# A change to a kernel

A Trainium2 kernel in raw Bass. Each change is traced through the code before it is run; then its result is given, and at the end why.

## The inputs

The reference program's inputs, by name, type and shape:

~~~text
x: float32 [100000, 64]
src: int32 [50000]
dst: int32 [50000]
edge_attr_16: float32 [50000, 16]
L0_gnn_W_l: float32 [64, 64]
L0_gnn_b_l: float32 [64]
L0_gnn_W_r: float32 [64, 64]
L0_gnn_b_r: float32 [64]
L0_gnn_W_e: float32 [16, 64]
L0_gnn_att: float32 [4, 16]
L0_gnn_bias: float32 [64]
L0_gnn_gamma: float32 [64]
L0_gnn_beta: float32 [64]
L1_gnn_W: float32 [64, 64]
L1_gnn_b: float32 [64]
~~~

## The kernel

This version passes the check below. Parts that the changes do not touch are left out, as marked.

~~~python
from contextlib import ExitStack
import concourse.bass as bass
from concourse import mybir
F32 = mybir.dt.float32
I32 = mybir.dt.int32
U32 = mybir.dt.uint32
ALU = mybir.AluOpType
ACT = mybir.ActivationFunctionType
AX_X = mybir.AxisListType.X
P = 128
N = 100000
E = 50000
D = 64
ED = 16
H = 4
C = D // H
TILES = 49
BLOCKS = -(-E // (P * TILES))
EP = BLOCKS * P * TILES
GROUP = 7
GROUPS = TILES // GROUP
ALLT = BLOCKS * TILES
CNT = D
DEN = D + 1
REC = D + 1 + H
ROW = D + 1
ROWS = 24
DVE_ROWS = 4
CHUNK = P * ROWS
CHUNKS = -(-N // CHUNK)
ZROWS = -(-N // (P * BLOCKS * GROUPS))
NT = P * ZROWS * BLOCKS * GROUPS
BIG = 1.0e30
SKIP = float(1 << 20)
LN_EPS = 1e-5
BN_EPS = 1e-5
SLOPE = 0.2
RSQRT_MAGIC = float(0x5F3759DF)
def build(nc, x, src, dst, ea, W_l, b_l, W_r, b_r, W_e, att, bias, gamma, beta, W2, b2, agg, x1t, out):
    ctx = ExitStack()
    with ctx:
        def sb(name, shape, dt=F32):
            return ctx.enter_context(nc.sbuf_tensor(name, shape, dt))
        def psum(name, shape):
            return ctx.enter_context(nc.psum_tensor(name, shape, F32))
        def sem(name):
            return ctx.enter_context(nc.semaphore(name))
        waits_passed = sem("waits_passed")
        def wait_alone(eng, signal, count):
            eng.wait_ge(signal, count)
            eng.sem_inc(waits_passed, 1)
# ... lines 52 to 63 left out
        ones = sb("ones", [1, P])
        eps = sb("eps", [P, 1])
        w_h = sb("w_h", [P, 2 * D])
        w_ea = sb("w_ea", [GROUP * ED + 2, GROUP * 2 * D])
        w_2 = sb("w_2", [P, 2 * D])
        block_last = sb("block_last", [1, BLOCKS], I32)
        chunk_first = sb("chunk_first", [1, CHUNKS], I32)
        blocks_f = sb("blocks_f", [1, CHUNKS])
        blocks_needed = sb("blocks_needed", [1, CHUNKS], I32)
        att_b = sb("att_b", [P, D])
        b2_b = sb("b2_b", [P, D])
        bn_b = sb("bn_b", [P, D])
        b_rows = sb("b_rows", [1, 512])
        stat_sum = sb("stat_sum", [1, 2 * D])
        ea_in = [sb(f"ea_in{s}", [P, GROUP * ED + 2]) for s in range(2)]
        ea_t = sb("ea_t", [GROUP * ED + 2, P])
        stats = sb("stats", [P, 2 * GROUP, 6])
        small = [sb(f"small{j}", [P, 7, 2 * GROUP]) for j in range(3)]
        small = [small[g % 2] for g in range(GROUPS - 1)] + [small[2]]
# ... lines 83 to 89 left out
        statd = sb("statd", [P, ROWS, 6])
        nw = [sb(f"nw{s}", [P, 8, ROWS]) for s in range(2)]
        work = sb("work", [P, 8 * ROWS * ROW + 3 * ROWS * D])
        def pieces(sizes, at=0):
            views = []
            for n in sizes:
                views.append(work[:, at:at + n])
                at += n
            return views
        dense = pieces([ROWS * ROW] * 8 + [ROWS * D] * 3)
        xd, ad, od, hd, sT = dense[0:3], dense[3:6], dense[6:8], dense[8:10], dense[10]
        vecs, bn, bn_ab = (sT[0:1, a * D:b * D].rearrange("p (j c) -> p j c", c=D) for a, b in ((0, 3), (3, 11), (11, 13)))
        edge_sizes = [2 * GROUP * D] * (GROUPS + 2) + [GROUP * P, GROUP * D, TILES * D] + [TILES * H] * 5 + \
            [3 * TILES * H, H * (TILES + 1), TILES]
        edge = pieces(edge_sizes)
        zero = work[:, sum(edge_sizes):sum(edge_sizes) + ZROWS * ROW]
        dst_i, prev_i, next_i = (v.bitcast(I32) for v in pieces([ALLT] * 3))
        block_in = work[0:1, 3 * ALLT:3 * ALLT + CHUNKS * BLOCKS].rearrange("p (m k) -> p m k", k=BLOCKS)
        xg = edge[0:GROUPS]
        edge = edge[GROUPS - 3:]
        sq = edge[3].rearrange("p (t c) -> p t c", c=D)
        hn, hT = edge[4], edge[5]
        zs = edge[6].rearrange("p (t c) -> p t c", c=D)
# ... lines 113 to 119 left out
        ps_z = psum("ps_z", [P, 1536])
        ps_e = psum("ps_e", [P, 512])
        ps_c = psum("ps_c", [P, 512])
        ps_o = [ps_t[0:1, 1024:1024 + D], ps_z[0:1, 1024:1024 + D]]
        def t3(ap, c):
            return ap.rearrange("p (t c) -> p t c", c=c)
        def rows_of(ap):
            return t3(ap, ROW)[:, :, 0:D]
        def over_c(ap, n):
            return ap.unsqueeze(len(ap.shape)).to_broadcast(list(ap.shape) + [n])
        def over_r(ap, n):
            return ap.unsqueeze(1).to_broadcast([ap.shape[0], n] + list(ap.shape[1:]))
        edges_in = sem("edges_in")
# ... lines 133 to 137 left out
        with nc.Block() as block:
            @block.sync
            def _(sp):
                def per_edge(ap):
                    return ap.rearrange("(k p t) -> p k t", p=P, t=TILES)
                def tile3(t):
                    return t[:, 0:ALLT].rearrange("p (k t) -> p k t", t=TILES)
                sp.dma_start(tile3(dst_i), per_edge(dst[1:1 + EP])).then_inc(edges_in, 16)
                sp.dma_start(tile3(prev_i), per_edge(dst[0:EP])).then_inc(edges_in, 16)
                sp.dma_start(tile3(next_i), per_edge(dst[2:2 + EP])).then_inc(edges_in, 16)
                sp.dma_start(tile3(src_i), per_edge(src)).then_inc(edges_in, 16)
                every = dst[1:1 + EP].rearrange("(k r) -> k r", r=P * TILES)
                sp.dma_start(block_last[:, :], every[:, P * TILES - 1:P * TILES].rearrange("k o -> o k"),
                             allow_slow_non_contiguous=True).then_inc(edges_in, 16)
            @block.scalar
            def _(act):
                act.wait_ge(cleared, 4)
                act.dma_start(w_h[0:D, 0:D], W_l).then_inc(weights_in, 16)
                act.dma_start(w_h[0:D, D:2 * D], W_l).then_inc(weights_in, 16)
                act.dma_start(w_h[D:2 * D, D:2 * D], W_r).then_inc(weights_in, 16)
                for j in range(GROUP):
                    act.dma_start(w_ea[j * ED:(j + 1) * ED, j * 2 * D + D:(j + 1) * 2 * D], W_e).then_inc(weights_in, 16)
                k0 = GROUP * ED
                for j in range(GROUP):
                    act.dma_start(w_ea[k0:k0 + 1, j * 2 * D:j * 2 * D + D], b_l.unsqueeze(0)).then_inc(weights_in, 16)
                    act.dma_start(w_ea[k0:k0 + 1, j * 2 * D + D:(j + 1) * 2 * D], b_l.unsqueeze(0)).then_inc(weights_in, 16)
                    act.dma_start(w_ea[k0 + 1:k0 + 2, j * 2 * D + D:(j + 1) * 2 * D], b_r.unsqueeze(0)).then_inc(weights_in, 16)
                act.dma_start(w_2[0:D, 0:D], W2).then_inc(weights_in, 16)
                act.dma_start(w_2[D:2 * D, D:2 * D], W2).then_inc(weights_in, 16)
                act.dma_start(att_b[:, :], att.rearrange("h c -> (h c)").partition_broadcast(P)).then_inc(weights_in, 16)
                act.dma_start(b2_b[:, :], b2.partition_broadcast(P)).then_inc(weights_in, 16)
                act.wait_ge(weights_in, 16 * (3 + GROUP + 3 * GROUP + 4))
            @block.gpsimd
            def _(pool):
                pool.memset(ident[:, :], 0.0).then_inc(ident_zero, 1)
                pool.wait_ge(ident_zero, 1)
                pool.affine_select(out=ident[:, :], in_=ident[:, :], compare_op=ALU.not_equal, fill=1.0,
                                   base=0, pattern=[[-1, P]], channel_multiplier=1).then_inc(ident_zero, 1)
                pool.iota(chunk_first[:, :], pattern=[[-CHUNK, CHUNKS]], base=(CHUNKS - 1) * CHUNK,
                          channel_multiplier=0).then_inc(chunks_known, 1)
                pool.wait_ge(chunks_known, 1)
                pool.memset(chunk_first[:, 0:1], N - CHUNK).then_inc(chunks_known, 1)
                pool.wait_ge(ident_zero, 2)
            @block.vector
            def _(dve):
                dve.memset(zero, 0.0).then_inc(cleared, 1)
                dve.memset(w_h[:, :], 0.0).then_inc(cleared, 1)
                dve.memset(w_ea[:, :], 0.0).then_inc(cleared, 1)
                dve.memset(w_2[:, :], 0.0).then_inc(cleared, 1)
                dve.memset(ones[:, :], 1.0)
                dve.memset(eps[:, :], LN_EPS)
                dve.memset(stat_sum[:, :], 0.0)
                dve.memset(run_m[:, :], -BIG)
                dve.memset(run_v[:, :], 0.0)
                for s in range(2):
                    dve.memset(ea_in[s][:, GROUP * ED:GROUP * ED + 2], 1.0)
                dve.memset(src_i[:, ALLT:ALLT + TILES], 0)
                dve.memset(dstg_i[:, ALLT:ALLT + TILES], 0)
                dve.wait_ge(edges_in, 80)
                dve.wait_ge(chunks_known, 2)
                dve.tensor_tensor(same[:, :], dst_i[:, :], prev_i[:, :], ALU.is_equal)
                dve.tensor_tensor(is_end[:, :], dst_i[:, :], next_i[:, :], ALU.not_equal)
                dve.tensor_tensor(block_in, over_r(block_last[:, :], CHUNKS),
                                  over_c(chunk_first[:, :], BLOCKS), ALU.is_ge)
                before = t3(prev_i[:, :], TILES)[:, :, 0]
                dve.tensor_tensor(t3(first[:, :], TILES), t3(dst_i[:, :], TILES), over_c(before, TILES), ALU.is_equal)
                dve.tensor_scalar(dstg_i[:, 0:ALLT], dst_i[:, :], float(N - 1), None, ALU.min)
                dve.drain()
                dve.reduce_sum(blocks_f[:, :], block_in, AX_X)
                dve.tensor_scalar(dis_dst[:, :], is_end[:, :], -SKIP, SKIP, ALU.mult, ALU.add)
                dve.drain()
                dve.tensor_copy(blocks_needed[:, :], blocks_f[:, :])
                dve.tensor_tensor(row_i[:, :], dst_i[:, :], dis_dst[:, :], ALU.add)
                dve.drain()
        def slot_use(k, g):
            return k * (GROUPS - GROUPS // 2) + g // 2 if g % 2 == 0 else k * (GROUPS // 2) + g // 2
        def norm_sums(dve, st, out, n):
            half = D // 2
            dve.tensor_tensor(out[:, 0, 0:n], st[:, 0:n, 1], st[:, 0:n, 4], ALU.add)
            dve.tensor_tensor(out[:, 1, 0:n], st[:, 0:n, 1], st[:, 0:n, 4], ALU.subtract)
            dve.tensor_tensor(out[:, 6, 0:n], st[:, 0:n, 2], st[:, 0:n, 5], ALU.add)
            dve.drain()
            dve.tensor_tensor(out[:, 1, 0:n], out[:, 1, 0:n], out[:, 1, 0:n], ALU.mult)
            dve.drain()
            return dve.scalar_tensor_tensor(out=out[:, 2, 0:n], in0=out[:, 1, 0:n], scalar=half / 2.0,
                                            in1=out[:, 6, 0:n], op0=ALU.mult, op1=ALU.add)
        def scan_over_partitions(dve, row, run, n, op0, op1, ps):
            dve.tensor_copy(row[0:n, :], ps[0:n, 0:2 * P])
            dve.tensor_copy(run[0:n, 0:1], run[0:n, P:P + 1])
            dve.drain()
            return dve.tensor_tensor_scan(run[0:n, 1:P + 1], row[0:n, P:2 * P], row[0:n, 0:P], run[0:n, 0:1], op0, op1)
# ... lines 229 to 250 left out
        sum_rows_t = sem("sum_rows_t")
        sum_run = sem("sum_run")
        sum_carry = sem("sum_carry")
        o_ready = sem("o_ready")
        o_squared = sem("o_squared")
        stats_psum = sem("stats_psum")
        def over_groups(eng, group, finish_block, before):
            def one_block(k, last):
                for g in range(1, GROUPS):
                    group(k, g)
                before(k, last)
                if not last:
                    group(k + 1, 0)
                finish_block(k)
            group(0, 0)
            with eng.Fori(0, BLOCKS - 1) as k:
                one_block(k, False)
            one_block(BLOCKS - 1, True)
        with nc.Block() as block:
            @block.sync
            def _(sp):
                ea_r = ea.rearrange("(k p t) c -> k p (t c)", p=P, t=TILES)
                with sp.Fori(0, BLOCKS) as k:
                    for g in range(GROUPS):
                        s, use = g % 2, slot_use(k, g)
                        sp.wait_ge(ea_turned[s], use + 1)
                        sp.dma_start(ea_in[s][:, 0:GROUP * ED],
                                     ea_r[bass.ds(k, 1), :, g * GROUP * ED:(g + 1) * GROUP * ED]
                                     .rearrange("k p c -> p (k c)")).then_inc(ea_landed[s], 16)
                        sp.dma_start(agg[bass.ds((k * GROUPS + g) * (P * ZROWS), P * ZROWS), :]
                                     .rearrange("(p r) c -> p (r c)", p=P), zero).then_inc(agg_zeroed, 16)
                sp.wait_ge(agg_zeroed, 16 * BLOCKS * GROUPS)
            @block.gpsimd
            def _(pool):
                with pool.Fori(0, BLOCKS) as k:
                    for g in range(GROUPS):
                        s = g
                        wait_alone(pool, idx_staged, k * GROUPS + (g + 1))
                        wait_alone(pool, xg_free[g], k + 1)
                        for t in range(GROUP):
                            for side in range(2):
                                a = (2 * t + side) * D
                                i = side * GROUP + t
                                pool.indirect_dma_start(
                                    xg[s][:, a:a + D], None, x,
                                    bass.IndirectOffsetOnAxis(ap=idx_stage[s][:, i:i + 1].bitcast(U32), axis=0),
                                    bounds_check=N - 1, oob_is_err=False).then_inc(gathered[s], 16)
            @block.scalar
            def _(act):
                def normalize(k, g):
                    s, n = g, k * GROUPS + (g + 1)
                    act.wait_ge(var_ready, n)
                    act.activation(small[g][:, 3, :], small[g][:, 2, :], ACT.Sqrt, bias=eps[:, :],
                                   scale=1.0 / D).then_inc(std_ready, 1)
                    act.wait_ge(scale_ready, n)
                    act.wait_ge(hT_psum, n)
# ... lines 307 to 324 left out
                def group(k, g):
                    normalize(k, g)
                    if g:
                        take_z(k, g - 1)
                    take_turned(k, g)
                def finish_block(k):
                    act.wait_ge(expo_in, k + 1)
                    act.activation(expo, expo, ACT.Exp).then_inc(expo_out, 1)
                    wait_alone(act, o_ready, k + 1)
                    act.activation(t3(wide, D), rec[:, bass.ds(k * TILES, TILES), 0:D], ACT.Square).then_inc(o_squared, 1)
                over_groups(act, group, finish_block, lambda k, last: take_z(k, GROUPS - 1))
            @block.tensor
# ... lines 337 to 382 left out
            def _(dve):
                def stage_indices(k, g):
                    a = k * TILES + g * GROUP
                    dve.tensor_copy(idx_stage[g][:, 0:GROUP], src_i[:, bass.ds(a, GROUP)])
                    dve.tensor_copy(idx_stage[g][:, GROUP:2 * GROUP], dstg_i[:, bass.ds(a, GROUP)]).then_inc(idx_staged, 1)
                def layer_norm(k, g):
                    s, n = g, k * GROUPS + (g + 1)
                    dve.wait_ge(gathered[g], (k + 1) * (2 * GROUP * 16))
                    stage_indices(k + 1, g)
                    for r in range(2 * GROUP):
                        dve.bn_stats(stats[:, r, :], xg[s][:, r * D:(r + 1) * D])
                    dve.drain()
                    norm_sums(dve, stats, small[g], 2 * GROUP).then_inc(var_ready, 1)
                    dve.wait_ge(std_ready, n)
                    dve.reciprocal(small[g][:, 4, :], small[g][:, 3, :])
                    dve.drain()
                    dve.scalar_tensor_tensor(out=small[g][:, 5, :], in0=small[g][:, 0, :], scalar=-0.5, in1=small[g][:, 4, :],
                                             op0=ALU.mult, op1=ALU.mult).then_inc(scale_ready, 1)
# ... lines 401 to 415 left out
                dve.sem_inc(z_ready, 1)
                def add_stats(k):
                    dve.wait_ge(stats_psum, k + 1)
                    for j in range(2):
                        part = stat_sum[:, j * D:(j + 1) * D]
                        dve.tensor_tensor(part, part, ps_o[j], ALU.add)
                def group(k, g):
                    if g == 1:
                        layer_norm(k, 1)
                    if 0 < g < GROUPS - 1:
                        layer_norm(k, g + 1)
                    if g:
                        logits(k, g - 1)
                def before_next(k, last):
                    if not last:
                        layer_norm(k + 1, 0)
                    logits(k, GROUPS - 1)
                def finish_block(k):
                    blk = bass.ds(k * TILES, TILES)
                    add_stats(k)
# ... lines 436 to 445 left out
                    dve.wait_ge(max_rows_t, k + 1)
                    scan_over_partitions(dve, row_m, run_m, H, ALU.add, ALU.max, ps_c).then_inc(max_run, 1)
                    dve.wait_ge(max_carry, k + 1)
                    dve.tensor_copy(mx[:, :, 0], ps_e[:, 0:H])
# ... lines 450 to 459 left out
                    dve.drain()
                    dve.tensor_scalar(expo, expo, 0.0, None, ALU.min).then_inc(expo_in, 1)
                    dve.wait_ge(expo_out, k + 1)
                    dve.tensor_tensor(rfac[:, :, :], expo[:, 0, :, :], over_r(same[:, blk], H), ALU.mult)
# ... lines 464 to 500 left out
                    dve.reciprocal(wide_d[:, :, :], wide_d[:, :, :])
                    dve.drain()
                    dve.tensor_tensor(heads, heads, over_c(wide_d[:, :, :], C), ALU.mult).then_inc(o_ready, 1)
                for j in range(2):
                    dve.memset(ps_o[j], 0.0)
                dve.drain()
                layer_norm(0, 0)
                over_groups(dve, group, finish_block, before_next)
                add_stats(BLOCKS)
                dve.drain()
        def chunk_at(ap, w, m):
            start = N - CHUNK if isinstance(m, int) and m == 0 else (CHUNKS - 1 - m) * CHUNK if isinstance(m, int) \
                else (CHUNKS - 1) * CHUNK - m * CHUNK
            return ap[bass.ds(start, CHUNK), :].rearrange("(p r) c -> p (r c)", p=P)
        def over_chunks(eng, step):
            def fixed(m):
                def at(lag):
                    c = m - lag
                    return (c, c % 2, c // 2, c % 3, c // 3) if 0 <= c < CHUNKS else None
                return at
            def looped(i, j):
                def at(lag):
                    c = j - lag
                    return (i * 6 + c, c % 2, i * 3 + c // 2, c % 3, i * 2 + c // 3)
                return at
            for m in range(3):
                step(fixed(m))
            assert (CHUNKS - 3) % 6 == 0
            with eng.Fori(0, (CHUNKS - 3) // 6) as i:
                for j in range(3, 9):
                    step(looped(i, j))
            for m in range(CHUNKS, CHUNKS + 2):
                step(fixed(m))
        def first_use(u):
            return isinstance(u, int) and u == 0
        def dense_sems(tag):
            return {n: [sem(f"{tag}_{n}{s}") for s in range(slots)]
                    for n, slots in (("landed", 3), ("free", 3), ("made", 2), ("stored", 2))}
        def dense_loads(sp, q, table, w, tiles, stored_blocks):
            def load(at):
                if at(0):
                    m, _, _, s, u = at(0)
                    sp.wait_ge(q["free"][s], u + 1)
                    sp.dma_start(tiles[s][:, 0:ROWS * w], chunk_at(table, w, m)).then_inc(q["landed"][s], 16)
                    sp.wait_ge(stored_blocks, sp.value_load(blocks_needed[0:1, bass.ds(m, 1)], min_val=1, max_val=BLOCKS))
                    sp.dma_start(ad[s], chunk_at(agg, ROW, m)).then_inc(q["landed"][s], 16)
            over_chunks(sp, load)
        def dense_store(eng, q, table, w, chunk):
            m, s, u, _, _ = chunk
            eng.wait_ge(q["made"][s], u + 1)
            eng.dma_start(chunk_at(table, w, m), od[s][:, 0:ROWS * w]).then_inc(q["stored"][s], 16)
            if first_use(u) and s == 0:
                eng.wait_ge(q["stored"][0], 16)
        def scatter_blocks(pool, stored, stored_blocks, block_ready=None):
            def finished(j):
                pool.wait_ge(stored[j % 2], 16 * TILES * (j // 2 + 1))
                pool.sem_inc(stored_blocks, 1)
            for j, k in enumerate(range(BLOCKS - 1, -1, -1)):
                if block_ready is not None:
                    pool.wait_ge(block_ready, j + 1)
                for t in range(TILES):
                    a = k * TILES + t
                    pool.indirect_dma_start(
                        agg, bass.IndirectOffsetOnAxis(ap=row_i[:, a:a + 1].bitcast(U32), axis=0),
                        rec[:, a, 0:ROW], None, bounds_check=N - 1, oob_is_err=False).then_inc(stored[j % 2], 16)
                    if j and t == 2:
                        finished(j - 1)
            finished(BLOCKS - 1)
        def row_stats(dve, tile, w, s):
            for r in range(ROWS):
                dve.bn_stats(statd[:, r, :], tile[:, r * w:r * w + D])
            dve.drain()
            return norm_sums(dve, statd, nw[s], ROWS)
        def normalize_rows(act, tile, w, s, rows):
            for r in rows:
                last = act.activation(hd[s][:, r * D:(r + 1) * D], tile[:, r * w:r * w + D], ACT.Relu,
                                      bias=nw[s][:, 5, r:r + 1], scale=nw[s][:, 4, r:r + 1])
            return last
        def scale_rows(dve, tile, w, s):
            for r in range(DVE_ROWS):
                dve.tensor_scalar(hd[s][:, r * D:(r + 1) * D], tile[:, r * w:r * w + D],
                                  nw[s][:, 4, r:r + 1], nw[s][:, 5, r:r + 1], ALU.mult, ALU.add)
        cnt_std = sem("cnt_std")
        bn_var = sem("bn_var")
        bn_std = sem("bn_std")
        bn_row = sem("bn_row")
        bn_psum = sem("bn_psum")
        o_stored = [sem(f"o_stored{j}") for j in range(2)]
        o_blocks = sem("o_blocks")
        o_scaled = sem("o_scaled")
        vecs_in = sem("vecs_in")
        vecs_copied = sem("vecs_copied")
        x1_sum = sem("x1_sum")
        x1_scale = sem("x1_scale")
        x1_h = sem("x1_h")
        x1_z = sem("x1_z")
        x1_gelu = sem("x1_gelu")
        q = dense_sems("x1")
        with nc.Block() as block:
            @block.gpsimd
            def _(pool):
                scatter_blocks(pool, o_stored, o_blocks, o_scaled)
            @block.sync
            def _(sp):
                for j, v in enumerate((bias, gamma, beta)):
                    sp.dma_start(vecs[:, j, :], v.unsqueeze(0)).then_inc(vecs_in, 16)
                dense_loads(sp, q, x, D, xd, o_blocks)
            @block.tensor
            def _(pe):
                pe.wait_ge(bn_row, 1)
                pe.matmul(ps_c[:, 0:2 * D], ones[:, :], bn_ab[:, :, :].rearrange("p j c -> p (j c)"),
                          start=True, stop=True).then_inc(bn_psum, 1)
                pe.wait_ge(vecs_copied, 1)
                def step(at):
                    if at(0):
                        m, s, _, _, _ = at(0)
                        pe.wait_ge(x1_gelu, m + 1)
                        for j in range(ROWS * D // 512):
                            pe.matmul(ps_z[:, j * 512:(j + 1) * 512], ones[:, :], b_rows[:, :], start=True, stop=False)
                        pe.wait_ge(x1_z, m + 1)
                        for j in range(ROWS * D // 512):
                            last = pe.matmul(ps_z[:, j * 512:(j + 1) * 512], ident[:, :], hd[s][:, j * 512:(j + 1) * 512],
                                             start=False, stop=True)
                        last.then_inc(x1_sum, 1)
                over_chunks(pe, step)
            @block.scalar
            def _(act):
                act.sem_inc(x1_gelu, 1)
                act.wait_ge(bn_var, 1)
                act.activation(bn[:, 4, :], bn[:, 1, :], ACT.Sqrt, bias=eps[0:1, :], scale=1.0).then_inc(bn_std, 1)
                act.activation(dis_dst[:, :], rec[:, :, CNT], ACT.Copy, bias=1.0, scale=1.0)
                act.drain()
                act.activation(dis_dst[:, :], dis_dst[:, :], ACT.Sqrt).then_inc(cnt_std, 1)
                def step(at):
                    if at(0):
                        m, s, _, s3, _ = at(0)
                        act.wait_ge(x1_scale, m + 1)
                        normalize_rows(act, xd[s3], D, s, range(0, ROWS // 2))
                    if at(1):
                        m, s, _, _, _ = at(1)
                        act.wait_ge(x1_sum, m + 1)
                        act.activation(hd[s], ps_z[:, :], ACT.Gelu).then_inc(x1_gelu, 1)
                    if at(0):
                        m, s, _, s3, _ = at(0)
                        normalize_rows(act, xd[s3], D, s, range(ROWS // 2, ROWS)).then_inc(x1_h, 1)
                    if at(2):
                        dense_store(act, q, x1t, ROW, at(2))
                over_chunks(act, step)
                for s in range(2):
                    act.wait_ge(q["stored"][s], 16 * ((CHUNKS + 1 - s) // 2))
            @block.vector
            def _(dve):
# ... lines 653 to 667 left out
                dve.drain()
                dve.tensor_tensor(bn[:, 7, :], bn[:, 6, :], bn_ab[:, 0, :], ALU.mult)
                dve.drain()
                dve.tensor_tensor(bn_ab[:, 1, :], bn[:, 7, :], vecs[:, 2, :], ALU.add).then_inc(bn_row, 1)
                dve.wait_ge(bn_psum, 1)
                dve.tensor_copy(bn_b[:, :], ps_c[:, 0:D])
                dve.tensor_copy(t3(b_rows[:, :], D), over_r(bn_ab[:, 1, :], 512 // D))
                dve.wait_ge(cnt_std, 1)
                dve.reciprocal(dis_dst[:, :], dis_dst[:, :])
                dve.drain().then_inc(vecs_copied, 1)
                dve.tensor_scalar(rec[:, :, CNT], dis_dst[:, :], -1.0, None, ALU.add)
                for j in range(BLOCKS - 1, -1, -1):
                    part = rec[:, j * TILES:(j + 1) * TILES, 0:D]
                    dve.tensor_tensor(part, part, over_r(bn_b[:, :], TILES), ALU.mult).then_inc(o_scaled, 1)
                dve.drain()
                def sums(chunk):
                    m, s, _, s3, u3 = chunk
                    dve.wait_ge(q["landed"][s3], (u3 + 1) * 32)
                    row_stats(dve, xd[s3], D, s)
                def scale_shift(chunk):
                    m, s, _, s3, u3 = chunk
                    v, y, t = nw[s][:, 3, :], nw[s][:, 4, :], nw[s][:, 6, :]
                    dve.drain()
                    dve.tensor_scalar(v, nw[s][:, 2, :], 1.0 / D, LN_EPS, ALU.mult, ALU.add)
                    dve.drain()
                    dve.tensor_scalar(t.bitcast(I32), v.bitcast(I32), 1, None, ALU.arith_shift_right)
                    dve.drain()
                    dve.tensor_scalar(y.bitcast(I32), t.bitcast(I32), -1.0, RSQRT_MAGIC, ALU.mult, ALU.add)
                    dve.drain()
                    for _ in range(3):
                        dve.scalar_tensor_tensor(out=t, in0=y, scalar=-0.5, in1=y, op0=ALU.mult, op1=ALU.mult)
                        dve.drain()
                        dve.tensor_tensor(t, t, v, ALU.mult)
                        dve.drain()
                        dve.scalar_tensor_tensor(out=y, in0=t, scalar=1.5, in1=y, op0=ALU.add, op1=ALU.mult)
                        dve.drain()
                    dve.scalar_tensor_tensor(out=nw[s][:, 5, :], in0=nw[s][:, 0, :], scalar=-0.5,
                                             in1=y, op0=ALU.mult, op1=ALU.mult).then_inc(x1_scale, 1)
                def add_h(chunk):
                    m, s, _, s3, _ = chunk
                    dve.wait_ge(x1_h, m + 1)
                    dve.tensor_tensor(t3(hd[s], D), t3(hd[s], D), rows_of(ad[s3]), ALU.add).then_inc(x1_z, 1)
                def add_x(chunk):
                    m, s, u, s3, _ = chunk
                    if not first_use(u):
                        dve.wait_ge(q["stored"][s], u * 16)
                    dve.tensor_scalar(t3(od[s], ROW)[:, :, D], t3(ad[s3], ROW)[:, :, CNT], 1.0, None, ALU.add)
                    dve.wait_ge(x1_gelu, m + 2)
                    dve.tensor_tensor(rows_of(od[s]), t3(xd[s3][:, 0:ROWS * D], D), t3(hd[s], D), ALU.add)
                    dve.drain().then_inc(q["made"][s], 1)
                    dve.drain().then_inc(q["free"][s3], 1)
                def step(at):
                    if at(0):
                        sums(at(0))
                    if at(2):
                        add_x(at(2))
                    if at(0):
                        scale_shift(at(0))
                    if at(1):
                        add_h(at(1))
                for s in range(3):
                    dve.sem_inc(q["free"][s], 1)
# ... lines 730 to 741 left out
        with nc.Block() as block:
            @block.gpsimd
            def _(pool):
                with pool.Fori(0, BLOCKS) as k:
                    for g in range(GROUPS):
                        s = g
                        wait_alone(pool, idx2_staged, k * GROUPS + (g + 1))
                        wait_alone(pool, x1g_free[g], k + 1)
                        for t in range(GROUP):
                            pool.indirect_dma_start(
                                xg[s][:, t * ROW:(t + 1) * ROW], None, x1t,
                                bass.IndirectOffsetOnAxis(ap=idx_stage[s][:, t:t + 1].bitcast(U32), axis=0),
                                bounds_check=N - 1, oob_is_err=False).then_inc(gathered2[s], 16)
            @block.scalar
            def _(act):
                with act.Fori(0, BLOCKS) as k:
                    for g in range(GROUPS):
                        s, n = g, k * GROUPS + (g + 1)
                        act.wait_ge(var2_ready, n)
                        act.activation(small[g][:, 3, 0:GROUP], small[g][:, 2, 0:GROUP], ACT.Sqrt, bias=eps[:, :],
                                       scale=1.0 / D).then_inc(std2_ready, 1)
                        wait_alone(act, scale2_ready, n)
                        for r in range(GROUP):
                            last = act.activation(rec[:, bass.ds(k * TILES + (g * GROUP + r), 1), 0:D]
                                                  .rearrange("p t c -> p (t c)"), xg[s][:, r * ROW:r * ROW + D], ACT.Relu,
                                                  bias=small[g][:, 5, r:r + 1], scale=small[g][:, 4, r:r + 1])
                        last.then_inc(h2_ready, 1)
                        act.drain().then_inc(x1g_free[s], 1)
            @block.tensor
            def _(pe):
                with pe.Fori(0, BLOCKS) as k:
                    wait_alone(pe, rows2, k + 1)
                    for j in range(2):
                        last = pe.transpose(ps_c[0:D, j * P:(j + 1) * P], pk[:, j, 0:D], ident[:, :])
                    last.then_inc(rows2_t, 1)
                    wait_alone(pe, run2, k + 1)
                    pe.transpose(ps_e[:, 0:D], run_v[0:D, 0:P], ident[0:D, 0:D]).then_inc(carry2, 1)
# ... lines 779 to 836 left out
        with nc.Block() as block:
            @block.gpsimd
            def _(pool):
                scatter_blocks(pool, m_stored, m_blocks)
            @block.sync
            def _(sp):
                dense_loads(sp, f, x1t, ROW, xd, m_blocks)
            @block.scalar
            def _(act):
                def step(at):
                    if at(0):
                        m, s, u, s3, _ = at(0)
                        act.wait_ge(out_var, m + 1)
                        act.activation(nw[s][:, 3, 0:ROWS], nw[s][:, 2, 0:ROWS], ACT.Sqrt, bias=eps[:, :],
                                       scale=1.0 / D).then_inc(out_std, 1)
                        act.wait_ge(out_scale, m + 1)
                        if not first_use(u):
                            act.wait_ge(s_psum, m - 1)
                        normalize_rows(act, xd[s3], ROW, s, range(DVE_ROWS, ROWS // 2))
                    if at(1):
                        m = at(1)[0]
                        act.wait_ge(s_psum, m + 1)
                        act.activation(sT, ps_t[:, :], ACT.Copy).then_inc(sT_ready, 1)
                    if at(0):
                        m, s, u, s3, _ = at(0)
                        normalize_rows(act, xd[s3], ROW, s, range(ROWS // 2, ROWS)).then_inc(out_h, 1)
                    if at(2):
                        dense_store(act, f, out, D, at(2))
                over_chunks(act, step)
                for s in range(2):
                    act.wait_ge(f["stored"][s], 16 * ((CHUNKS + 1 - s) // 2))
            @block.tensor
            def _(pe):
                def step(at):
                    if at(0):
                        m, s, _, _, _ = at(0)
                        wait_alone(pe, out_s, m + 1)
                        for j in range(ROWS // 2):
                            last = pe.transpose(ps_t[:, j * P:(j + 1) * P], hd[s][:, j * P:(j + 1) * P], ident[:, :])
                        last.then_inc(s_psum, 1)
                        pe.wait_ge(y_taken, m + 1)
                        pe.wait_ge(sT_ready, m + 1)
                        for j in range(ROWS // 2):
                            last = pe.matmul(ps_z[:, j * P:(j + 1) * P], sT[:, j * P:(j + 1) * P], w_2[:, :],
                                             start=True, stop=True)
                        last.then_inc(y_psum, 1)
                over_chunks(pe, step)
            @block.vector
            def _(dve):
                def sums(chunk):
                    m, s, _, s3, u3 = chunk
                    dve.wait_ge(f["landed"][s3], (u3 + 1) * 32)
                    row_stats(dve, xd[s3], ROW, s).then_inc(out_var, 1)
                def scale_shift(chunk):
                    m, s, u, s3, u3 = chunk
                    dis, rstd, inv_deg = t3(xd[s3], ROW)[:, :, D], nw[s][:, 6, 0:ROWS], nw[s][:, 7, 0:ROWS]
                    scale, shift = nw[s][:, 4, 0:ROWS], nw[s][:, 5, 0:ROWS]
                    dve.tensor_tensor(inv_deg, dis, dis, ALU.mult)
                    dve.wait_ge(out_std, m + 1)
                    dve.reciprocal(rstd, nw[s][:, 3, 0:ROWS])
                    dve.drain()
                    dve.tensor_tensor(scale, rstd, inv_deg, ALU.mult)
                    dve.drain()
                    dve.scalar_tensor_tensor(out=shift, in0=nw[s][:, 0, 0:ROWS], scalar=-0.5, in1=scale,
                                             op0=ALU.mult, op1=ALU.mult)
                    dve.drain().then_inc(out_scale, 1)
                    if not first_use(u):
                        dve.wait_ge(s_psum, m - 1)
                    scale_rows(dve, xd[s3], ROW, s)
                def add_sum(chunk):
                    m, s, _, s3, _ = chunk
                    dve.wait_ge(out_h, m + 1)
                    dve.scalar_tensor_tensor(out=t3(hd[s], D), in0=t3(hd[s], D), scalar=0.0, in1=rows_of(ad[s3]),
                                             op0=ALU.max, op1=ALU.add).then_inc(out_s, 1)
                def add_bias(chunk):
                    m, s, u, s3, _ = chunk
                    if not first_use(u):
                        dve.wait_ge(f["stored"][s], u * 16)
                    dve.tensor_tensor(t3(od[s][:, 0:ROWS * D], D), rows_of(xd[s3]), over_r(b2_b[:, :], ROWS), ALU.add)
                    dve.drain().then_inc(f["free"][s3], 1)
                def finish(chunk):
                    m, s, _, _, _ = chunk
                    dve.wait_ge(y_psum, m + 1)
                    dve.tensor_tensor(od[s][:, 0:ROWS * D], od[s][:, 0:ROWS * D], ps_z[:, :], ALU.add)\
                        .then_inc(f["made"][s], 1)
                    dve.drain().then_inc(y_taken, 1)
                def step(at):
                    if at(0):
                        sums(at(0))
                        scale_shift(at(0))
                    if at(1):
                        add_sum(at(1))
                    if at(2):
                        finish(at(2))
                    if at(1):
                        add_bias(at(1))
                for s in range(3):
                    dve.sem_inc(f["free"][s], 1)
                dve.sem_inc(y_taken, 1)
                over_chunks(dve, step)
_INS = ["x", "src", "dst", "edge_attr_16", "L0_gnn_W_l", "L0_gnn_b_l", "L0_gnn_W_r", "L0_gnn_b_r", "L0_gnn_W_e",
        "L0_gnn_att", "L0_gnn_bias", "L0_gnn_gamma", "L0_gnn_beta", "L1_gnn_W", "L1_gnn_b"]
def kernel(**inputs):
# ... lines 940 to 948 left out
    aps = [nc.dram_tensor(f"in_{n}", arrays[n].shape, mybir.dt.from_np(arrays[n].dtype), kind="ExternalInput").ap()
           for n in _INS]
    agg = nc.dram_tensor("agg", (NT, ROW), F32, kind="Internal").ap()
    x1t = nc.dram_tensor("x1t", (N, ROW), F32, kind="Internal").ap()
    out = nc.dram_tensor("out_x", (N, D), F32, kind="ExternalOutput").ap()
# ... lines 954 to 957 left out
~~~

## The check

Each version is built for the chip and then run in the instruction-level simulator with its race detector on. The run must end, and the outputs must be finite and agree with the reference within bounds. A version can fail by a data race, a semaphore race, a deadlock, NaN or inf, wrong values, a read of memory that it has not written, or a refusal by the build. The simulator fills memory that was never written with NaN and refuses most reads of bytes that still belong to an earlier tile.

## Change 1, to the kernel above

~~~diff
--- before.py
+++ after.py
@@ -26,8 +26,11 @@
 ROW = D + 1
 ROWS = 24
 DVE_ROWS = 4
+DVE_ROWS_X = 8
 CHUNK = P * ROWS
 CHUNKS = -(-N // CHUNK)
+X_CHUNKS = (CHUNKS - 1) // BLOCKS
+assert X_CHUNKS * BLOCKS == CHUNKS - 1 and X_CHUNKS < GROUPS
 ZROWS = -(-N // (P * BLOCKS * GROUPS))
 NT = P * ZROWS * BLOCKS * GROUPS
 BIG = 1.0e30
@@ -35,7 +38,6 @@
 LN_EPS = 1e-5
 BN_EPS = 1e-5
 SLOPE = 0.2
-RSQRT_MAGIC = float(0x5F3759DF)
 def build(nc, x, src, dst, ea, W_l, b_l, W_r, b_r, W_e, att, bias, gamma, beta, W2, b2, agg, x1t, out):
     ctx = ExitStack()
     with ctx:
@@ -73,7 +75,8 @@
         att_b = sb("att_b", [P, D])
         b2_b = sb("b2_b", [P, D])
         bn_b = sb("bn_b", [P, D])
-        b_rows = sb("b_rows", [1, 512])
+        b_rows = w_ea[0:1, 0:512]
+        norm_x = sb("norm_x", [P, 2, CHUNKS * ROWS])
         stat_sum = sb("stat_sum", [1, 2 * D])
         ea_in = [sb(f"ea_in{s}", [P, GROUP * ED + 2]) for s in range(2)]
         ea_t = sb("ea_t", [GROUP * ED + 2, P])
@@ -103,6 +106,7 @@
             [3 * TILES * H, H * (TILES + 1), TILES]
         edge = pieces(edge_sizes)
         zero = work[:, sum(edge_sizes):sum(edge_sizes) + ZROWS * ROW]
+        x_rows = work[:, sum(edge_sizes) + ZROWS * ROW:][:, 0:ROWS * D]
         dst_i, prev_i, next_i = (v.bitcast(I32) for v in pieces([ALLT] * 3))
         block_in = work[0:1, 3 * ALLT:3 * ALLT + CHUNKS * BLOCKS].rearrange("p (m k) -> p m k", k=BLOCKS)
         xg = edge[0:GROUPS]
@@ -209,17 +213,23 @@
                 dve.tensor_copy(blocks_needed[:, :], blocks_f[:, :])
                 dve.tensor_tensor(row_i[:, :], dst_i[:, :], dis_dst[:, :], ALU.add)
                 dve.drain()
+        def chunk_at(ap, w, m):
+            start = N - CHUNK if isinstance(m, int) and m == 0 else (CHUNKS - 1 - m) * CHUNK if isinstance(m, int) \
+                else (CHUNKS - 1) * CHUNK - m * CHUNK
+            return ap[bass.ds(start, CHUNK), :].rearrange("(p r) c -> p (r c)", p=P)
         def slot_use(k, g):
             return k * (GROUPS - GROUPS // 2) + g // 2 if g % 2 == 0 else k * (GROUPS // 2) + g // 2
-        def norm_sums(dve, st, out, n):
+        def norm_sums(dve, st, out, n, mean2=None, var_d=None):
             half = D // 2
-            dve.tensor_tensor(out[:, 0, 0:n], st[:, 0:n, 1], st[:, 0:n, 4], ALU.add)
+            mean2 = out[:, 0, 0:n] if mean2 is None else mean2
+            var_d = out[:, 2, 0:n] if var_d is None else var_d
+            dve.tensor_tensor(mean2, st[:, 0:n, 1], st[:, 0:n, 4], ALU.add)
             dve.tensor_tensor(out[:, 1, 0:n], st[:, 0:n, 1], st[:, 0:n, 4], ALU.subtract)
             dve.tensor_tensor(out[:, 6, 0:n], st[:, 0:n, 2], st[:, 0:n, 5], ALU.add)
             dve.drain()
             dve.tensor_tensor(out[:, 1, 0:n], out[:, 1, 0:n], out[:, 1, 0:n], ALU.mult)
             dve.drain()
-            return dve.scalar_tensor_tensor(out=out[:, 2, 0:n], in0=out[:, 1, 0:n], scalar=half / 2.0,
+            return dve.scalar_tensor_tensor(out=var_d, in0=out[:, 1, 0:n], scalar=half / 2.0,
                                             in1=out[:, 6, 0:n], op0=ALU.mult, op1=ALU.add)
         def scan_over_partitions(dve, row, run, n, op0, op1, ps):
             dve.tensor_copy(row[0:n, :], ps[0:n, 0:2 * P])
@@ -254,6 +264,8 @@
         o_ready = sem("o_ready")
         o_squared = sem("o_squared")
         stats_psum = sem("stats_psum")
+        x_landed = sem("x_landed")
+        x_taken = sem("x_taken")
         def over_groups(eng, group, finish_block, before):
             def one_block(k, last):
                 for g in range(1, GROUPS):
@@ -270,6 +282,7 @@
             @block.sync
             def _(sp):
                 ea_r = ea.rearrange("(k p t) c -> k p (t c)", p=P, t=TILES)
+                sp.dma_start(x_rows, chunk_at(x, D, 0)).then_inc(x_landed, 16)
                 with sp.Fori(0, BLOCKS) as k:
                     for g in range(GROUPS):
                         s, use = g % 2, slot_use(k, g)
@@ -279,6 +292,10 @@
                                      .rearrange("k p c -> p (k c)")).then_inc(ea_landed[s], 16)
                         sp.dma_start(agg[bass.ds((k * GROUPS + g) * (P * ZROWS), P * ZROWS), :]
                                      .rearrange("(p r) c -> p (r c)", p=P), zero).then_inc(agg_zeroed, 16)
+                        j = g - (GROUPS - X_CHUNKS) + 1
+                        if 0 <= j < X_CHUNKS:
+                            wait_alone(sp, x_taken, k * X_CHUNKS + (j + 1))
+                            sp.dma_start(x_rows, chunk_at(x, D, k * X_CHUNKS + (j + 1))).then_inc(x_landed, 16)
                 sp.wait_ge(agg_zeroed, 16 * BLOCKS * GROUPS)
             @block.gpsimd
             def _(pool):
@@ -419,6 +436,13 @@
                     for j in range(2):
                         part = stat_sum[:, j * D:(j + 1) * D]
                         dve.tensor_tensor(part, part, ps_o[j], ALU.add)
+                def sums_of_x(m):
+                    dve.wait_ge(x_landed, (m + 1) * 16)
+                    for r in range(ROWS):
+                        dve.bn_stats(statd[:, r, :], x_rows[:, r * D:(r + 1) * D])
+                    dve.drain().then_inc(x_taken, 1)
+                    at = bass.ds(m * ROWS, ROWS)
+                    norm_sums(dve, statd, nw[0], ROWS, norm_x[:, 1, at], norm_x[:, 0, at])
                 def group(k, g):
                     if g == 1:
                         layer_norm(k, 1)
@@ -426,6 +450,8 @@
                         layer_norm(k, g + 1)
                     if g:
                         logits(k, g - 1)
+                    if g >= GROUPS - X_CHUNKS:
+                        sums_of_x(k * X_CHUNKS + (g - GROUPS + X_CHUNKS + 1))
                 def before_next(k, last):
                     if not last:
                         layer_norm(k + 1, 0)
@@ -504,14 +530,11 @@
                 for j in range(2):
                     dve.memset(ps_o[j], 0.0)
                 dve.drain()
+                sums_of_x(0)
                 layer_norm(0, 0)
                 over_groups(dve, group, finish_block, before_next)
                 add_stats(BLOCKS)
                 dve.drain()
-        def chunk_at(ap, w, m):
-            start = N - CHUNK if isinstance(m, int) and m == 0 else (CHUNKS - 1 - m) * CHUNK if isinstance(m, int) \
-                else (CHUNKS - 1) * CHUNK - m * CHUNK
-            return ap[bass.ds(start, CHUNK), :].rearrange("(p r) c -> p (r c)", p=P)
         def over_chunks(eng, step):
             def fixed(m):
                 def at(lag):
@@ -535,7 +558,7 @@
             return isinstance(u, int) and u == 0
         def dense_sems(tag):
             return {n: [sem(f"{tag}_{n}{s}") for s in range(slots)]
-                    for n, slots in (("landed", 3), ("free", 3), ("made", 2), ("stored", 2))}
+                    for n, slots in (("landed", 3), ("sums_landed", 3), ("free", 3), ("made", 2), ("stored", 2))}
         def dense_loads(sp, q, table, w, tiles, stored_blocks):
             def load(at):
                 if at(0):
@@ -543,7 +566,7 @@
                     sp.wait_ge(q["free"][s], u + 1)
                     sp.dma_start(tiles[s][:, 0:ROWS * w], chunk_at(table, w, m)).then_inc(q["landed"][s], 16)
                     sp.wait_ge(stored_blocks, sp.value_load(blocks_needed[0:1, bass.ds(m, 1)], min_val=1, max_val=BLOCKS))
-                    sp.dma_start(ad[s], chunk_at(agg, ROW, m)).then_inc(q["landed"][s], 16)
+                    sp.dma_start(ad[s], chunk_at(agg, ROW, m)).then_inc(q["sums_landed"][s], 16)
             over_chunks(sp, load)
         def dense_store(eng, q, table, w, chunk):
             m, s, u, _, _ = chunk
@@ -576,11 +599,12 @@
                 last = act.activation(hd[s][:, r * D:(r + 1) * D], tile[:, r * w:r * w + D], ACT.Relu,
                                       bias=nw[s][:, 5, r:r + 1], scale=nw[s][:, 4, r:r + 1])
             return last
-        def scale_rows(dve, tile, w, s):
-            for r in range(DVE_ROWS):
+        def scale_rows(dve, tile, w, s, rows):
+            for r in range(rows):
                 dve.tensor_scalar(hd[s][:, r * D:(r + 1) * D], tile[:, r * w:r * w + D],
                                   nw[s][:, 4, r:r + 1], nw[s][:, 5, r:r + 1], ALU.mult, ALU.add)
         cnt_std = sem("cnt_std")
+        x_std = sem("x_std")
         bn_var = sem("bn_var")
         bn_std = sem("bn_std")
         bn_row = sem("bn_row")
@@ -616,7 +640,7 @@
                         m, s, _, _, _ = at(0)
                         pe.wait_ge(x1_gelu, m + 1)
                         for j in range(ROWS * D // 512):
-                            pe.matmul(ps_z[:, j * 512:(j + 1) * 512], ones[:, :], b_rows[:, :], start=True, stop=False)
+                            pe.matmul(ps_z[:, j * 512:(j + 1) * 512], ones[:, :], b_rows, start=True, stop=False)
                         pe.wait_ge(x1_z, m + 1)
                         for j in range(ROWS * D // 512):
                             last = pe.matmul(ps_z[:, j * 512:(j + 1) * 512], ident[:, :], hd[s][:, j * 512:(j + 1) * 512],
@@ -631,18 +655,21 @@
                 act.activation(dis_dst[:, :], rec[:, :, CNT], ACT.Copy, bias=1.0, scale=1.0)
                 act.drain()
                 act.activation(dis_dst[:, :], dis_dst[:, :], ACT.Sqrt).then_inc(cnt_std, 1)
+                act.activation(norm_x[:, 0, :], norm_x[:, 0, :], ACT.Sqrt, bias=eps[:, :], scale=1.0 / D)\
+                    .then_inc(x_std, 1)
                 def step(at):
                     if at(0):
-                        m, s, _, s3, _ = at(0)
+                        m, s, _, s3, u3 = at(0)
                         act.wait_ge(x1_scale, m + 1)
-                        normalize_rows(act, xd[s3], D, s, range(0, ROWS // 2))
+                        act.wait_ge(q["landed"][s3], (u3 + 1) * 16)
+                        normalize_rows(act, xd[s3], D, s, range(DVE_ROWS_X, (DVE_ROWS_X + ROWS) // 2))
                     if at(1):
                         m, s, _, _, _ = at(1)
                         act.wait_ge(x1_sum, m + 1)
                         act.activation(hd[s], ps_z[:, :], ACT.Gelu).then_inc(x1_gelu, 1)
                     if at(0):
                         m, s, _, s3, _ = at(0)
-                        normalize_rows(act, xd[s3], D, s, range(ROWS // 2, ROWS)).then_inc(x1_h, 1)
+                        normalize_rows(act, xd[s3], D, s, range((DVE_ROWS_X + ROWS) // 2, ROWS)).then_inc(x1_h, 1)
                     if at(2):
                         dense_store(act, q, x1t, ROW, at(2))
                 over_chunks(act, step)
@@ -671,7 +698,7 @@
                 dve.tensor_tensor(bn_ab[:, 1, :], bn[:, 7, :], vecs[:, 2, :], ALU.add).then_inc(bn_row, 1)
                 dve.wait_ge(bn_psum, 1)
                 dve.tensor_copy(bn_b[:, :], ps_c[:, 0:D])
-                dve.tensor_copy(t3(b_rows[:, :], D), over_r(bn_ab[:, 1, :], 512 // D))
+                dve.tensor_copy(t3(b_rows, D), over_r(bn_ab[:, 1, :], 512 // D))
                 dve.wait_ge(cnt_std, 1)
                 dve.reciprocal(dis_dst[:, :], dis_dst[:, :])
                 dve.drain().then_inc(vecs_copied, 1)
@@ -680,33 +707,27 @@
                     part = rec[:, j * TILES:(j + 1) * TILES, 0:D]
                     dve.tensor_tensor(part, part, over_r(bn_b[:, :], TILES), ALU.mult).then_inc(o_scaled, 1)
                 dve.drain()
-                def sums(chunk):
+                dve.wait_ge(x_std, 1)
+                dve.reciprocal(norm_x[:, 0, :], norm_x[:, 0, :])
+                dve.drain()
+                dve.scalar_tensor_tensor(out=norm_x[:, 1, :], in0=norm_x[:, 1, :], scalar=-0.5, in1=norm_x[:, 0, :],
+                                         op0=ALU.mult, op1=ALU.mult)
+                dve.drain()
+                def scale_shift(chunk):
+                    m, s, u, s3, u3 = chunk
+                    if not first_use(u):
+                        dve.wait_ge(x1_sum, m - 1)
+                    dve.tensor_copy(nw[s][:, 4:6, 0:ROWS],
+                                    norm_x[:, :, bass.ds(m * ROWS, ROWS)])
+                    dve.drain().then_inc(x1_scale, 1)
+                    dve.wait_ge(q["landed"][s3], (u3 + 1) * 16)
+                    scale_rows(dve, xd[s3], D, s, DVE_ROWS_X)
+                def add_h(chunk):
                     m, s, _, s3, u3 = chunk
-                    dve.wait_ge(q["landed"][s3], (u3 + 1) * 32)
-                    row_stats(dve, xd[s3], D, s)
-                def scale_shift(chunk):
-                    m, s, _, s3, u3 = chunk
-                    v, y, t = nw[s][:, 3, :], nw[s][:, 4, :], nw[s][:, 6, :]
-                    dve.drain()
-                    dve.tensor_scalar(v, nw[s][:, 2, :], 1.0 / D, LN_EPS, ALU.mult, ALU.add)
-                    dve.drain()
-                    dve.tensor_scalar(t.bitcast(I32), v.bitcast(I32), 1, None, ALU.arith_shift_right)
-                    dve.drain()
-                    dve.tensor_scalar(y.bitcast(I32), t.bitcast(I32), -1.0, RSQRT_MAGIC, ALU.mult, ALU.add)
-                    dve.drain()
-                    for _ in range(3):
-                        dve.scalar_tensor_tensor(out=t, in0=y, scalar=-0.5, in1=y, op0=ALU.mult, op1=ALU.mult)
-                        dve.drain()
-                        dve.tensor_tensor(t, t, v, ALU.mult)
-                        dve.drain()
-                        dve.scalar_tensor_tensor(out=y, in0=t, scalar=1.5, in1=y, op0=ALU.add, op1=ALU.mult)
-                        dve.drain()
-                    dve.scalar_tensor_tensor(out=nw[s][:, 5, :], in0=nw[s][:, 0, :], scalar=-0.5,
-                                             in1=y, op0=ALU.mult, op1=ALU.mult).then_inc(x1_scale, 1)
-                def add_h(chunk):
-                    m, s, _, s3, _ = chunk
+                    dve.wait_ge(q["sums_landed"][s3], (u3 + 1) * 16)
                     dve.wait_ge(x1_h, m + 1)
-                    dve.tensor_tensor(t3(hd[s], D), t3(hd[s], D), rows_of(ad[s3]), ALU.add).then_inc(x1_z, 1)
+                    dve.scalar_tensor_tensor(out=t3(hd[s], D), in0=t3(hd[s], D), scalar=0.0, in1=rows_of(ad[s3]),
+                                             op0=ALU.max, op1=ALU.add).then_inc(x1_z, 1)
                 def add_x(chunk):
                     m, s, u, s3, _ = chunk
                     if not first_use(u):
@@ -717,8 +738,6 @@
                     dve.drain().then_inc(q["made"][s], 1)
                     dve.drain().then_inc(q["free"][s3], 1)
                 def step(at):
-                    if at(0):
-                        sums(at(0))
                     if at(2):
                         add_x(at(2))
                     if at(0):
@@ -885,7 +904,7 @@
             def _(dve):
                 def sums(chunk):
                     m, s, _, s3, u3 = chunk
-                    dve.wait_ge(f["landed"][s3], (u3 + 1) * 32)
+                    dve.wait_ge(f["landed"][s3], (u3 + 1) * 16)
                     row_stats(dve, xd[s3], ROW, s).then_inc(out_var, 1)
                 def scale_shift(chunk):
                     m, s, u, s3, u3 = chunk
@@ -902,9 +921,10 @@
                     dve.drain().then_inc(out_scale, 1)
                     if not first_use(u):
                         dve.wait_ge(s_psum, m - 1)
-                    scale_rows(dve, xd[s3], ROW, s)
+                    scale_rows(dve, xd[s3], ROW, s, DVE_ROWS)
                 def add_sum(chunk):
-                    m, s, _, s3, _ = chunk
+                    m, s, _, s3, u3 = chunk
+                    dve.wait_ge(f["sums_landed"][s3], (u3 + 1) * 16)
                     dve.wait_ge(out_h, m + 1)
                     dve.scalar_tensor_tensor(out=t3(hd[s], D), in0=t3(hd[s], D), scalar=0.0, in1=rows_of(ad[s3]),
                                              op0=ALU.max, op1=ALU.add).then_inc(out_s, 1)
~~~

### Trace

1. The hunks in order:
   - Constants: `DVE_ROWS_X = 8`, `X_CHUNKS` and an assert. `RSQRT_MAGIC` is dropped.
   - `b_rows` becomes `w_ea[0:1, 0:512]`. `norm_x` [P, 2, CHUNKS*ROWS] is new.
   - `x_rows` is a view of `work` behind `zero`.
   - `chunk_at` moves up. `norm_sums` gains `mean2` and `var_d`.
   - `x_landed` and `x_taken` are new. The SP loop loads x chunks and the Vector queue runs `sums_of_x`.
   - `dense_sems` gains `sums_landed`; the agg load increments that instead.
   - `scale_rows` takes a row count. `x_std` is new.
   - x1 block: row statistics leave, `scale_shift` copies from `norm_x`, and Vector normalizes rows 0..7.
   - Last block: waits of 32 become 16 plus `sums_landed`.

2. Constants. P*TILES = 6272, so BLOCKS = 8. CHUNK = 3072, so CHUNKS = 33. X_CHUNKS = 32/8 = 4, 4*8 = 32, and 4 < 7. The assert holds.

3. Does `x_rows` fit in `work`?
   - `work` holds 8*1560 + 3*1536 = 17088 floats.
   - `edge_sizes`: 9*896 = 8064, +896 +448 +3136 = 12544, +5*196 = 13524, +588 = 14112, +200 = 14312, +49 = 14361.
   - `zero` is 14*65 = 910, ending at 15271. `x_rows` then takes 15271..16807, inside 17088.
   - The setup views `dst_i`, `prev_i`, `next_i` and `block_in` end at 1176 + 264 = 1440.
   - `xd`, `hd` and `sT` overlay these bytes only in later blocks.
   - The views on lines 113 to 119 are left out; the printed lines show no other user of this range.

4. SBUF growth is 1584*4 - 2048 = 4288 bytes per partition. Several allocations are left out, so no total can be formed.

5. Can `b_rows` share `w_ea`? The weights sit there for the edge block. The new writer is `dve.tensor_copy(t3(b_rows, D), ...)` in the x1 block, a Block later. The PE reads it after `pe.wait_ge(vecs_copied, 1)`, raised by a Vector drain following the copy. Both `ones` and `b_rows` are one row on partition 0, as before. Printed code shows no later use of `w_ea` as weights.

6. x chunk numbering.
   - SP first issues chunk 0. Inside the loop j = g - 2, so g = 2..5 issue m = k*4 + 1 .. k*4 + 4.
   - k=0: 1..4; k=3: 13..16; k=7: 29..32. `chunk_at` gives 98304 - m*3072: 95232 at m=1 and 0 at m=32.
   - Vector calls `sums_of_x(0)` before the loop, then `group(k, g)` for g = 3..6 gives k*4 + g - 2, again 1..4 at k=0 and 29..32 at k=7. Every chunk is summed once and all 792 columns of each `norm_x` plane are written.

7. Buffer reuse. Before issuing chunk m, SP waits `x_taken` >= m, meaning chunks 0..m-1 were taken. `dve.drain().then_inc(x_taken, 1)` follows the 24 `bn_stats`. Vector waits `x_landed` >= (m+1)*16 with only one such DMA in flight, so partial increments of two loads cannot mix. The Trainium skill's warning about in-flight DMAs sharing a semaphore is thereby met.

8. Can the new SP wait deadlock the edge pipeline, since it holds back later `ea` loads?
   - At SP iteration g=3 of block k it waits for chunk k*4+1, taken at the end of Vector `group(k, 3)`. The `ea` load for g=3 is already issued in that iteration.
   - Vector `group(k, 3)` runs `layer_norm(k, 4)` and `logits(k, 2)`. The former waits `std_ready`, the first act of Scalar `normalize(k, 4)`, behind Scalar `group(k, 3)`, which ends in `take_turned(k, 3)`: the turned tile of group 3 is the furthest the printed call order asks for.
   - g=4 and g=5 repeat this with `ea` 4 and 5. At g=6 there is no wait, so `ea` 6 goes out once chunk k*4+3 is taken.
   - Next block's g=2 wait needs chunk (k+1)*4, taken in `group(k, 6)`, whose load left at g=5.
   - In the other direction, Vector `group(k, 3)` waits for a load behind `ea` of g=2, which needs only group 0's slot turned. The g=5 load sits behind group 3's slot.
   - The bodies of `take_turned` and the PE loop are partly left out; on the printed order no cycle forms.

9. Same-engine hazards in `sums_of_x`. `statd` is complete at the drain. `norm_sums` drains before squaring and before the final operation. Its final write to `norm_x` goes undrained there, but nothing in that block reads it; the next `sums_of_x` touches `nw[0]` and `statd` only after drains, and the block ends with `dve.drain()`.

10. Normalization arithmetic. `norm_x[:, 0]` is the variance times D, `[:, 1]` is twice the mean. Scalar forms sqrt(var/D + 1e-5) and raises `x_std`. Vector waits for it, takes the reciprocal, drains, and sets plane 1 to mean2*(-0.5)*rstd. `nw[s][:, 4:6]` thus receives scale then shift, the indices `normalize_rows` and `scale_rows` read. Both sides of the copy are [128, 2, 24]. Scalar raises `x_std` before its first `x1_scale` wait, so there is no cycle.

11. Reuse of `nw[s]` and `hd[s]` after the old `sums` wait vanished. Chunk m waits `x1_sum` >= m-1, so chunk m-2 was consumed by the PE after its `x1_h`; Scalar's reads of the old `nw[s]` are done. Does Gelu for m-2 still write `hd[s]`? `add_x` of m-2 precedes in the same step, waits `x1_gelu` >= m, and count m means chunk m-2's Gelu is done with the initial 1. Its drains finish the reads of `hd[s]` before `scale_rows`. Steps 0 and 1 have no predecessor; step 2 asks `x1_sum` >= 1, delivered after `add_h(0)` at step 1. The middle trip m=15 asks 14 and m=32 asks 31, both fed by the preceding step.

12. Row cover: Vector 0..7, Scalar 8..15 and 16..23. Vector's rows lack Relu until `op0=ALU.max` in `add_h`. Between `scale_rows(m)` and `add_h(m)` a drain always stands: at step 1 the one in `scale_shift(1)`, at step 33 those in `add_x(31)`.

13. Split landing semaphores. xd: Scalar and Vector both wait `landed` >= (u3+1)*16 before reading. ad: `add_h` waits `sums_landed` one step before `add_x` reads CNT. The `free` increment follows `add_x`, after `x1_h`, hence after Scalar's wait too; the next load cannot overtake either wait. In the last block `sums` waits for xd and `add_sum` for ad, and `add_bias` frees the slot after both. Scalar there follows `out_scale`, itself after Vector's wait.

14. SP still issues xd(m), waits for scattered blocks, then ad(m). Consumers now start earlier, but no wait was added on SP in those blocks, so progress is unchanged. Nine more semaphores are few by themselves.

15. Weighing. No printed line yields a race, bad read or wrong value. The riskiest new access is Vector writing `hd[s]` rows 0..7 early; it is closed by `dve.wait_ge(x1_sum, m - 1)` together with `add_x`'s `dve.wait_ge(x1_gelu, m + 2)`. Residual risk lies in the unseen PE order against SP's new wait, and in SBUF space. The forecast is a pass.

Verdict before the run: it passes the check (chance of passing: 80 in 100).

### Result

The version passed the check.

## Why change 1 passed

A near version deadlocked:

~~~text
DeadlockException: Deadlock detected!
simulate(): machine quiescent with 9 timeline(s) still parked — deadlock:
  Core 0: DVE waits for ACT, ACT waits for PE, PE waits for SP, SP waits for DVE.
  The program has branches, so an instruction said to be still to come may never run.
  Core 0: DVE is stuck at I-2367 (Reciprocal, kernel.py:413): std_ready (Sem127) is 2 and must be >= 3. ACT I-718 (Activation, kernel.py:319) adds 1 on each pass of its loop, and ACT is stuck in that loop at I-756; 12 more instructions would add to it.
[cut]
~~~

From that version to this one:

~~~diff
--- before.py
+++ after.py
@@ -286,7 +286,4 @@
                 with sp.Fori(0, BLOCKS) as k:
                     for g in range(GROUPS):
-                        if g < X_CHUNKS:
-                            sp.wait_ge(x_taken, k * X_CHUNKS + (g + 1))
-                            sp.dma_start(x_rows, chunk_at(x, D, k * X_CHUNKS + (g + 1))).then_inc(x_landed, 16)
                         s, use = g % 2, slot_use(k, g)
                         sp.wait_ge(ea_turned[s], use + 1)
@@ -296,4 +293,8 @@
                         sp.dma_start(agg[bass.ds((k * GROUPS + g) * (P * ZROWS), P * ZROWS), :]
                                      .rearrange("(p r) c -> p (r c)", p=P), zero).then_inc(agg_zeroed, 16)
+                        j = g - (GROUPS - X_CHUNKS) + 1
+                        if 0 <= j < X_CHUNKS:
+                            wait_alone(sp, x_taken, k * X_CHUNKS + (j + 1))
+                            sp.dma_start(x_rows, chunk_at(x, D, k * X_CHUNKS + (j + 1))).then_inc(x_landed, 16)
                 sp.wait_ge(agg_zeroed, 16 * BLOCKS * GROUPS)
             @block.gpsimd
~~~

The easiest place to break is the new `x_taken` wait on the SP queue, because later `ea` loads queue behind it. Vector takes chunks 1 to 4 of block 0 only in `group(k, g)` with `g >= GROUPS - X_CHUNKS`, that is g = 3 to 6.

In the near version SP waited for `k * X_CHUNKS + (g + 1)` ahead of the `ea` load whenever `g < X_CHUNKS`. At k=0, g=1 it needed `x_taken` 2 while only chunk 0 had been taken. The `ea` load of group 1 therefore never left.

The message fits. `std_ready` is 2, for groups 0 and 1, and Vector's `layer_norm(0, 2)` needs 3. Scalar is likely held in `take_turned(k, g)` for group 1, waiting for PE, and PE for the load. SP waits for Vector. The PE and `take_turned` lines are left out, so those two links are likely.

Now `j = g - (GROUPS - X_CHUNKS) + 1` sets j = g - 2, and the wait stands after the `ea` load. At g=3 SP waits for chunk 1, taken in Vector `group(0, 3)`; the printed call order of that group asks for `ea` only up to group 3, already issued. The deciding rule comes from code and message: a wait on an in-order queue must not stand ahead of a load that its own signal needs.

The trace in hindsight. The forecast was right. Step 8 decided it: it asked whether the SP wait could hold back `ea` loads and followed Vector, Scalar and SP through g = 3 to 6 and into the next block. The near version's cycle is the one that step excluded.

Recounted and right: `x_rows` at 15271 to 16807 of 17088, 4288 bytes of growth, chunks 1 to 4 and 29 to 32, `x1_sum` 1, 14 and 31, and nine new semaphores. 

Steps 3, 4 and 8 rested partly on left-out lines. The pass settles, for the simulator, the doubts of steps 3 and 8; that the build accepted the kernel settles the space doubt of step 4. A chip was not run.

To carry over. When a load with its own back-pressure wait is added to an in-order DMA queue, check which loads stand behind that wait, and whether the consumer that raises the awaited semaphore needs one of them first.
